# A change to a kernel

A Trainium2 kernel in raw Bass. Each change is traced through the code before it is run; then its result is given, and at the end why.

## The inputs

The reference program's inputs, by name, type and shape:

~~~text
x: float32 [64, 128, 512]
fside_16xSxS_0: float32 [16, 128, 128]
cond_64: float32 [64, 64]
mask_BxS_bk0: bool [64, 128]
mask_BxS_bf1: bool [64, 128]
L0_cond_g_in: float32 [512]
L0_cond_null_attn_bias: float32 [16]
L0_cond_Wq: float32 [512, 1024]
L0_cond_Wkv: float32 [512, 128]
L0_cond_Wo: float32 [1024, 512]
L0_cond_g_out: float32 [512]
L1_cond_g_norm: float32 [512]
L1_cond_Wq: float32 [512, 1024]
L1_cond_Wkv: float32 [512, 128]
L1_cond_q_scale: float32 [64]
L1_cond_k_scale: float32 [64]
L1_cond_null_attn_bias: float32 [16]
L1_cond_w0: float32 [1, 512]
L1_cond_b0: float32 [512]
L1_cond_g0: float32 [512]
L1_cond_w1: float32 [512, 512]
L1_cond_b1: float32 [512]
L1_cond_g1: float32 [512]
L1_cond_w2: float32 [512, 16]
L1_cond_b2: float32 [16]
L1_cond_Wout: float32 [1024, 512]
L1_cond_g_out: float32 [512]
~~~

## The kernel

This version passes the check below. Parts that the changes do not touch are left out, as marked.

~~~python
from contextlib import ExitStack
import concourse.bass as bass
from concourse import mybir
F32 = mybir.dt.float32
F32R = mybir.dt.float32r
U8 = mybir.dt.uint8
ALU = mybir.AluOpType
ACT = mybir.ActivationFunctionType
AX = mybir.AxisListType
P = 128
EPS = 1e-5
NEG = -1e38
# ... lines 13 to 17 left out
        self.layer, self.batch, self.done, self.prev, self.same, self.sdone, self.before, self.side, self.vdone = (
            layer, batch, done, prev, same, sdone, before, side, vdone)
# ... lines 20 to 26 left out
def wait(eng, sem, value):
    if isinstance(value, int) and value <= 0:
        return
    eng.wait_ge(sem, value)
# ... lines 31 to 62 left out
        if u:
            stage(u)
def row(ap, n):
# ... lines 66 to 79 stand in the diff
    INNER = L0["Wq"].shape[1]
    DH = INNER // H
    KC = D // P
    PAIRS = H // 2
    COLS = INNER + 2 * DH
    HG = 6
    QB = [(0, HG * DH), (HG * DH, 2 * HG * DH), (2 * HG * DH, COLS)]
    QH = [(0, HG), (HG, 2 * HG), (2 * HG, H)]
# ... lines 88 to 94 stand in the diff
            return where.enter_context(nc.sbuf_tensor(name, shape, dt))
        def sem(name):
            return ctx.enter_context(nc.semaphore(name))
        psum = ctx.enter_context(nc.psum_tensor("psum", [P, 8, 512], F32))
        Q = [psum[:, b, :] for b in range(3)]
# ... lines 100 to 110 stand in the diff
        null_v_col = sb("null_v_col", [P, 1])
        ident = sb("ident", [P, P])
        eps_col = sb("eps_col", [P, 1])
        root_col = sb("root_col", [P, 1])
        keys = [sb(f"keys{n}", [P, 2, 1 + S]) for n in range(2)]
        xa = sb("xa", [P, D])
        keep = [sb(f"keep{n}", [P, S], U8) for n in range(2)]
        xa_loaded = sem("xa_loaded")
        keep_loaded = [sem(f"keep_loaded{n}") for n in range(2)]
        first_loads = [(xa[:, :], x[0], xa_loaded), (keep[0][:, :], row(keep0[0], S), keep_loaded[0]),
                       (keep[1][:, :], row(keep1[0], S), keep_loaded[1])]
        setup(nc, ctx, null_kv, bias0, L0, L1, first_loads, dict(
            KC=KC, COLS=COLS, INNER=INNER, DH=DH, H=H, D=D, S=S, PAIRS=PAIRS, NG=NG, w_hi=w_hi, w_lo=w_lo, wo_hi=wo_hi, wo_lo=wo_lo,
            bias=bias, g_out=g_out, k_scale=k_scale, null_v=null_v, null_v_col=null_v_col, ident=ident,
            eps_col=eps_col, root_col=root_col, keys=keys, psum=psum))
        x_res = sb("x_res", [P, D])
        x1 = sb("x1", [P, D])
        x1_res = sb("x1_res", [P, D])
        x_out = sb("x_out", [P, D])
        xn = sb("xn", [P, D])
# ... lines 131 to 145 stand in the diff
        mv_in = sb("mv_in", [P, 2])
        rstd_in = sb("rstd_in", [P, 1])
# ... lines 148 to 152 left out
        norm_sq = sb("norm_sq", [P, H + 1])
        norm_ln = sb("norm_ln", [P, H + 1])
        norm_inv = sb("norm_inv", [P, H + 1])
        neg_max = sb("neg_max", [P, NG, 2, 2])
        den = sb("den", [P, NG, 2, 2])
        den_inv = sb("den_inv", [P, NG, 2, 2])
# ... lines 159 to 164 left out
        q_squared = [sem(f"q_squared{n}") for n in range(3)]
        norm_summed = [sem(f"norm_summed{n}") for n in range(3)]
# ... lines 167 to 174 stand in the diff
        pad_started = sem("pad_started")
        pad_neg_done, masked_bias_done = sem("pad_neg_done"), sem("masked_bias_done")
        scores_done = [sem(f"scores_done{n}") for n in range(NG)]
        biased = [sem(f"biased{n}") for n in range(NG)]
        max_done = [sem(f"max_done{n}") for n in range(NG)]
        exp_done = [sem(f"exp_done{n}") for n in range(NG)]
        den_inv_done = [sem(f"den_inv_done{n}") for n in range(NG)]
        probs_done = [sem(f"probs_done{n}") for n in range(NG)]
        pt_done = [sem(f"pt_done{n}") for n in range(NG)]
        pt_copied = [sem(f"pt_copied{n}") for n in range(NG)]
        values_done = [sem(f"values_done{n}") for n in range(2)]
        o_hi_done = [sem(f"o_hi_done{n}") for n in range(2)]
        o_lo_done = [sem(f"o_lo_done{n}") for n in range(2)]
# ... lines 188 to 193 left out
        def _(sp):
            def load_xa(batch):
                sp.dma_start(xa[:, :], x[batch]).then_inc(xa_loaded, 16)
            def load_x_res(batch):
                sp.dma_start(x_res[:, :], x[batch]).then_inc(x_res_loaded, 16)
            def load_keep(layer, batch):
                src = (keep0, keep1)[layer][batch]
# ... lines 201 to 207 stand in the diff
                if u.layer == 0 and not last(u):
                    wait_apart(sp, xn_done, u.done, sp_passed)
                    load_xa(u.batch + 1)
                if not last(u):
                    wait_apart(sp, pad_neg_done, u.done, sp_passed)
                    load_keep(u.layer, u.batch + 1)
            def finish(u):
                wait_apart(sp, layer_done[u.layer], u.sdone, sp_passed)
# ... lines 216 to 218 left out
                else:
                    sp.dma_start(out[u.batch], x_out[:, :]).then_inc(out_stored, 16)
                if (u.layer == 1 and not last(u)) or (u.layer == 0 and isinstance(u.batch, int) and u.batch == 0):
# ... lines 222 to 228 stand in the diff
        def _(pe):
            def transpose_x(u):
                wait(pe, xn_done, u.done)
                wait(pe, keys_ready, u.prev)
                for c in range(KC):
                    t = nc.tensor.transpose(Q[2][:, c * P:(c + 1) * P], xn[:, c * P:(c + 1) * P], ident[:, :])
                t.then_inc(xt_done, 1)
            def project(u, banks):
                for b in banks:
                    if b == 2:
                        wait(pe, x_lo_done, u.done)
                    else:
                        wait(pe, qt_copied[b], u.prev)
                    lo, hi = QB[b]
                    n = 0
                    for xs, ws in ((x_hi, w_hi), (x_hi, w_lo), (x_lo, w_hi)):
                        for c in range(KC):
                            m = nc.tensor.matmul(Q[b][:, 0:hi - lo], xs[:, c * P:(c + 1) * P], ws[u.layer][:, c, lo:hi],
# ... lines 247 to 249 left out
            def transpose_k(u):
                wait(pe, k_ready, u.done)
                wait(pe, q_ready[2], u.done)
                nc.tensor.transpose(Q[2][:, 0:P], k_dup[:, :, :].rearrange("p a d -> p (a d)"), ident[:, :]).then_inc(kt_done, 1)
            def transpose_q(u):
# ... lines 255 to 264 stand in the diff
                    if g == 0:
                        wait(pe, keys_ready, u.done)
                    wait(pe, qt_copied[g // 2], u.done)
                    if g < 2:
# ... lines 269 to 300 stand in the diff
                        wait(pe, o_hi_done[b], u.done)
                    wait(pe, y_read, u.prev)
                if p == 2:
                    for b in range(2):
                        wait(pe, o_lo_done[b], u.done)
                os, ws = ((o_hi, wo_hi), (o_hi, wo_lo), (o_lo, wo_hi))[p]
                for j in range(PAIRS):
                    m = nc.tensor.matmul(Y[:, 0:D], os[:, j * P:(j + 1) * P], ws[u.layer][:, j, :],
# ... lines 309 to 333 left out
        def _(act):
            def root(var, tmp, res, ready, between, finished, u):
                wait(act, ready, u.done)
                nc.scalar.activation(tmp, var, ACT.Ln, bias=eps_col[:, 0:1]).then_inc(between, 1)
                wait(act, between, u.done)
                nc.scalar.activation(res, tmp, ACT.Exp, scale=-0.5).then_inc(finished, 1)
# ... lines 340 to 343 left out
            def split_x(u):
                wait(act, xt_done, u.done)
                nc.scalar.copy(x_hi[:, :], Q[2][:, :]).then_inc(x_hi_done, 1)
            def take_q(u, b):
# ... lines 348 to 351 left out
                nc.scalar.copy(q_sb[:, lo * DH:hi * DH], Q[b][:, 0:(hi - lo) * DH]).then_inc(q_ready[b], 1)
            def square(u, b):
# ... lines 354 to 357 left out
                if b == 2:
                    nc.scalar.activation(k_dup[:, 0, :], Q[2][:, KO:KO + DH], ACT.Square, accum_out=norm_sq[:, H:H + 1])
                nc.scalar.activation(q_sb[:, lo * DH:hi * DH], Q[b][:, 0:(hi - lo) * DH], ACT.Square).then_inc(q_squared[b], 1)
            def inverse_root(u, b):
# ... lines 362 to 368 left out
                nc.scalar.activation(norm_inv[:, lo:hi], norm_ln[:, lo:hi], ACT.Exp, scale=-0.5,
                                     bias=root_col[:, 0:1]).then_inc(norm_inv_done[b], 1)
# ... lines 371 to 395 stand in the diff
                           (part(take_pt, (0, 1)), u), (part(take_q, 0), w), (rstd_of_input, n), (part(take_q, 1), w),
                           (part(take_pt, (2, 3)), u), (take_qt, w), (split_o, u))
            def unit_queries(u, w):
                run_stages((part(inverse_root, 2), w), (part(square, 0), w), (part(square, 1), w), (part(inverse_root, 0), w),
                           (part(take_pt, (0, 1)), u), (part(inverse_root, 1), w), (part(take_pt, (2, 3)), u))
            def late(u, v, w, n):
                run_stages((part(exponential, (0,)), u), (split_x, w), (part(exponential, (1, 2)), u),
                           (part(square, 2), w), (part(exponential, (3,)), u))
                unit_queries(u, w)
                run_stages((rstd_of_input, n), (take_qt, w), (rstd_of_output, v), (split_o, u))
            def meet(u, v, w, n):
                run_stages((part(exponential, (0, 1)), u), (rstd_of_output, v), (part(exponential, (2,)), u),
                           (rstd_of_input, w), (part(exponential, (3,)), u), (split_x, w), (part(square, 2), w))
# ... lines 409 to 412 left out
        def _(dve):
# ... lines 414 to 421 left out
            def normalise(u):
                wait(dve, rstd_in_done, u.done)
                wait(dve, xt_done, u.prev)
                nc.vector.tensor_scalar(xn[:, :], (xa, x1)[u.layer][:, :], mv_in[:, 0:1], rstd_in[:, 0:1], ALU.subtract,
                                        ALU.mult).then_inc(xn_done, 1)
            def split_x(u):
                wait(dve, x_hi_done, u.done)
                nc.vector.tensor_tensor(x_lo[:, :], Q[2][:, :], x_hi[:, :].bitcast(F32), ALU.subtract).then_inc(x_lo_done, 1)
            def take_kv(u):
                kv = Q[2]
                if u.layer == 0:
                    wait(dve, proj_done[2], u.done)
# ... lines 434 to 441 stand in the diff
            def norms(u, b):
                if u.layer == 0:
# ... lines 444 to 446 left out
                nc.vector.tensor_reduce(norm_sq[:, lo:hi], q_sb[:, lo * DH:hi * DH].rearrange("p (h d) -> p h d", d=DH),
                                        AX.X, ALU.add).then_inc(norm_summed[b], 1)
# ... lines 449 to 451 left out
            def unit_q(u, b):
# ... lines 453 to 456 left out
                if b == 2:
                    nc.vector.tensor_scalar(k_dup[:, :, :], Q[2][:, KO:KO + DH].unsqueeze(1).to_broadcast([P, 2, DH]),
                                            norm_inv[:, H:H + 1], None, ALU.mult).then_inc(k_ready, 1)
                nc.vector.tensor_tensor(q_sb[:, lo * DH:hi * DH].rearrange("p (h d) -> p h d", d=DH),
                                        Q[b][:, 0:(hi - lo) * DH].rearrange("p (h d) -> p h d", d=DH),
                                        norm_inv[:, lo:hi].unsqueeze(2).to_broadcast([P, hi - lo, DH]),
                                        ALU.mult).then_inc(q_ready[b], 1)
            def take_kt(u):
                wait(dve, kt_done, u.done)
                for e in range(2):
                    half = slice(e * DH, (e + 1) * DH)
                    t = nc.vector.tensor_scalar(keys[u.layer][half, e, 1:1 + S], Q[2][half, 0:S], k_scale[u.layer][half, 0:1], None, ALU.mult)
                t.then_inc(keys_ready, 1)
            def add_bias(u, groups):
                for g in groups:
# ... lines 472 to 493 stand in the diff
                nc.vector.bn_stats(bn_out[:, :], Y[:, 0:D]).then_inc(bn_out_done, 1)
                wait_apart(dve, bn_out_done, u.done, dve_passed)
# ... lines 496 to 501 left out
                nc.vector.scalar_tensor_tensor(dst[:, :], Y[:, 0:D], mv_out[:, 0:1], g_out[u.layer][:, :], ALU.subtract,
                                               ALU.mult).then_inc(y_read, 1)
            def end_finish(u):
# ... lines 505 to 508 left out
                nc.vector.scalar_tensor_tensor(dst[:, :], dst[:, :], rstd_out[:, 0:1], res[:, :], ALU.mult,
                                               ALU.add).then_inc(layer_done[u.layer], 1)
# ... lines 511 to 527 left out
            def meet(u, v, w, n):
                run_stages((part(add_bias, (0, 1)), u), (part(row_max, (0, 1)), u), (split_o, v), (part(inverse_sum, (0, 1)), u),
                           (start_finish, v), (part(add_bias, (2, 3)), u), (end_finish, v), (input_statistics, w),
                           (part(row_max, (2, 3)), u), (normalise, w), (part(inverse_sum, (2, 3)), u), (split_x, w),
                           (take_kv, w), (part(norms, 2), w), (part(unit_q, 2), w))
# ... lines 533 to 540 stand in the diff
            for n in range(2):
                nc.gpsimd.memset(pad_neg[n][:, 0:1], 0.0).then_inc(pad_started, 1)
            pool.wait_ge(pad_started, 2)
            def mask_bias(u):
                wait(pool, keep_loaded[u.layer], u.sdone * 16)
                wait_apart(pool, masked_bias_done, u.prev, pool_passed)
# ... lines 547 to 567 stand in the diff
            run_units(pool, lambda u: None, slot, slot, slot, NB)
def setup(nc, ctx, null_kv, bias0, L0, L1, first_loads, v):
    KC, COLS, INNER, DH, H, D, S, PAIRS, NG = (v[n] for n in ("KC", "COLS", "INNER", "DH", "H", "D", "S", "PAIRS", "NG"))
    w_hi, w_lo, wo_hi, wo_lo, bias, g_out, k_scale, keys = (
        v[n] for n in ("w_hi", "w_lo", "wo_hi", "wo_lo", "bias", "g_out", "k_scale", "keys"))
    null_v, null_v_col, ident, eps_col, root_col, psum = (
        v[n] for n in ("null_v", "null_v_col", "ident", "eps_col", "root_col", "psum"))
    layers = (L0, L1)
    diagonals = nc.dram_tensor("diagonals", [H, 2 * S], F32, kind="Internal").ap()
    with ExitStack() as scratch:
        def sb(name, shape, dt=F32):
            return scratch.enter_context(nc.sbuf_tensor(name, shape, dt))
        def sem(name):
            return ctx.enter_context(nc.semaphore(name))
# ... lines 582 to 584 left out
        null_k = sb("null_k", [P, DH])
        null_k_col = sb("null_k_col", [P, 1])
        null_bias = [sb(f"null_bias{n}", [P, H]) for n in range(2)]
        scale_col = sb("scale_col", [P, 2])
        nk_sq = sb("nk_sq", [P, DH])
        nk = sb("nk", [P, 4])
        rows = sb("rows", [P, 5, D])
        h = sb("h", [P, D])
        sig = sb("sig", [P, D])
        h_t = sb("h_t", [P, D])
        w1 = sb("w1", [P, KC, D])
        w2 = sb("w2", [P, KC, H])
        b2 = sb("b2", [P, H])
        bn = sb("bn", [P, 6])
        mv = sb("mv", [P, 2])
        rs = sb("rs", [P, 2])
# ... lines 601 to 606 stand in the diff
            sem(n) for n in ("null_loaded", "gain_loaded", "rest_loaded", "rows_loaded", "w1_loaded"))
        raw_loaded = [sem(f"raw_loaded{n}") for n in range(RAW)]
# ... lines 609 to 614 stand in the diff
        diag_loaded = [sem(f"diag_loaded{c}") for c in range(NG)]
        halves = [slice(e * DH, (e + 1) * DH) for e in range(2)]
        null_loads = [(null_k[:, :], row(null_kv[0], DH))]
        for half in halves:
            null_loads += [(null_k_col[half, :], null_kv[0].unsqueeze(1)), (null_v_col[half, :], null_kv[1].unsqueeze(1)),
                           (scale_col[half, 0:1], L1["q_scale"].unsqueeze(1)), (scale_col[half, 1:2], L1["k_scale"].unsqueeze(1))]
        gain_loads = [(g_in[n][:, :], L["g_in"].rearrange("(c p) -> p c", p=P)) for n, L in enumerate(layers)]
# ... lines 622 to 632 stand in the diff
        pieces = [("in", n, c) for n in range(2) for c in range(KC)] + [("out", n, c) for n in range(2) for c in range(PAIRS // 2)]
        IN = 2 * KC
        lo_engine = ["pool" if kind == "out" and c % 2 else "dve" for kind, n, c in pieces[:-1]] + ["dve"]
        def split_piece(i):
# ... lines 637 to 641 left out
            return slot[:, 0:2 * D], flat(wo_hi), flat(wo_lo)
        def wait_piece(eng, i):
            eng.wait_ge(raw_loaded[i % RAW], 32 * (i // RAW + 1))
        def wait_lo(eng, i):
            eng.wait_ge(lo_done[lo_engine[i]], sum(e == lo_engine[i] for e in lo_engine[:i + 1]))
        order = []
        between = [0, 0, 0, 0, 3, 1, 0, 1, 1, 0]
        for phase, count in enumerate(between):
            order += [("piece", None)] * count + [("phase", phase)]
        order += [("piece", None)] * (len(pieces) - sum(between))
# ... lines 652 to 656 left out
        with nc.Block() as program:
            marks = {}
            @program.vector
            def _(dve):
                V = nc.vector
# ... lines 662 to 667 left out
                def low_part(i):
# ... lines 669 to 673 left out
                    if kind == "in":
                        V.scalar_tensor_tensor(lo, src, g_in[n][:, c:c + 1], hi.bitcast(F32), ALU.mult,
                                               ALU.subtract).then_inc(lo_done["dve"], 1)
                    else:
                        V.tensor_tensor(lo, src, hi.bitcast(F32), ALU.subtract).then_inc(lo_done["dve"], 1)
# ... lines 679 to 702 left out
                def last_layer():
                    dve.wait_ge(pe_step, 4)
                    step(V.tensor_tensor(diag_sb[:, :], psum[:, 1, 0:H], b2[:, :], ALU.add), "diagonals")
                def diagonals_transposed():
                    dve.wait_ge(pe_step, 5)
                    V.tensor_copy(diag_t[:, :], psum[0:H, 2, 0:S]).then_inc(diag_computed, 1)
# ... lines 709 to 711 left out
                step(V.memset(keys[0][:, :, :], 0.0))
                step(V.memset(keys[1][:, :, :], 0.0))
                step(V.memset(eps_col[:, :], EPS))
                step(V.memset(root_col[:, :], LN_NORM_ROOT))
                step(V.memset(k_scale[0][:, :], DH ** -0.5))
                dve.wait_ge(null_loaded, 16 * len(null_loads))
                step(V.tensor_tensor(nk_sq[:, :], null_k[:, :], null_k[:, :], ALU.mult))
                step(V.tensor_reduce(nk[:, 0:1], nk_sq[:, :], AX.X, ALU.add))
                step(V.tensor_scalar(nk[:, 1:2], nk[:, 0:1], NORM_FLOOR, None, ALU.max), "null key's norm")
                step(V.scalar_tensor_tensor(k_scale[1][:, :], scale_col[:, 0:1], 8.0, scale_col[:, 1:2], ALU.mult, ALU.mult))
                for e, half in enumerate(halves):
                    step(V.tensor_tensor(keys[0][half, e, 0:1], null_k_col[half, :], k_scale[0][half, :], ALU.mult))
                dve.wait_ge(act_step, 2)
# ... lines 725 to 740 stand in the diff
            @program.sync
            def _(sp):
                start(sp, null_loads, null_loaded)
                for i, (kind, n, c) in enumerate(pieces):
                    if i == 5:
                        start(sp, w1_loads, w1_loaded)
                    if i == IN:
                        start(sp, rest_loads, rest_loaded)
                    if i >= RAW:
                        wait_lo(sp, i - RAW)
                    L, slot, loaded = layers[n], i % RAW, raw_loaded[i % RAW]
                    if kind == "in":
                        sp.dma_start(raw[:, slot, 0:INNER], L["Wq"][c * P:(c + 1) * P, :]).then_inc(loaded, 16)
                        sp.dma_start(raw[:, slot, INNER:INNER + 2 * DH], L["Wkv"][c * P:(c + 1) * P, :]).then_inc(loaded, 16)
                    else:
                        for k in range(2):
                            j = 2 * c + k
                            sp.dma_start(raw[:, slot, k * D:(k + 1) * D], L["Wo"][j * P:(j + 1) * P, :]).then_inc(loaded, 16)
                for dst, src, loaded in first_loads:
                    sp.dma_start(dst, src).then_inc(loaded, 16)
            @program.scalar
            def _(act):
# ... lines 763 to 771 left out
                def high_part(i):
# ... lines 773 to 775 left out
                    if i == 0:
                        act.wait_ge(gain_loaded, 16 * len(gain_loads))
                    if kind == "in":
                        nc.scalar.mul(hi, src, g_in[n][:, c:c + 1]).then_inc(hi_done, 1)
                    else:
                        nc.scalar.copy(hi, src).then_inc(hi_done, 1)
                def rstd(layer):
                    step(f"statistics {layer}", lambda: nc.scalar.activation(rs[:, 0:1], mv[:, 1:2], ACT.Ln, bias=eps_col[:, 0:1]))
                    step(f"statistics {layer}", lambda: nc.scalar.activation(rs[:, 1:2], rs[:, 0:1], ACT.Exp, scale=-0.5))
                def exponential(layer):
                    step(f"normed {layer}", lambda: nc.scalar.activation(sig[:, :], h[:, :], ACT.Exp, scale=-1.0))
                def store_diagonals():
                    act.wait_ge(diag_computed, 1)
                    act.dma_start(diagonals[:, 0:S], diag_t[:, :]).then_inc(diag_stored, 16)
                    act.wait_ge(neg_tile_done, 1)
                    act.dma_start(diagonals[:, S:2 * S], neg_tile[:, :]).then_inc(diag_stored, 16)
# ... lines 792 to 794 left out
                step("null key's norm", lambda: nc.scalar.activation(nk[:, 3:4], nk[:, 2:3], ACT.Exp, scale=-0.5, bias=root_col[:, 0:1]))
                for what, k in order:
# ... lines 797 to 799 left out
                        continue
                    high_part(k)
# ... lines 802 to 815 stand in the diff
                               allow_small_or_imprecise_dtypes=True).then_inc(pos_done, 1)
                nc.gpsimd.memset(neg_tile[:, :], NEG).then_inc(neg_tile_done, 1)
                nc.gpsimd.memset(ident[:, :], 0.0).then_inc(ident_zero, 1)
                pool.wait_ge(ident_zero, 1)
# ... lines 820 to 842 stand in the diff
                        pool.wait_ge(hi_done, i + 1)
                        nc.gpsimd.tensor_tensor(lo, src, hi.bitcast(F32), ALU.subtract).then_inc(lo_done["pool"], 1)
            @program.tensor
            def _(pe):
                pe.wait_ge(ident_done, 1)
                def transposed_h(layer):
                    pe.wait_ge(dve_step, marks[f"silu {layer}"])
                    for c in range(KC):
                        t = nc.tensor.transpose(psum[:, 0, c * P:(c + 1) * P], h[:, c * P:(c + 1) * P], ident[:, :])
# ... lines 852 to 855 left out
                for c in range(KC):
                    m = nc.tensor.matmul(psum[:, 1, :], h_t[:, c * P:(c + 1) * P], w1[:, c, :], start=(c == 0), stop=(c == KC - 1))
# ... lines 858 to 860 left out
                for c in range(KC):
                    m = nc.tensor.matmul(psum[:, 1, 0:H], h_t[:, c * P:(c + 1) * P], w2[:, c, :], start=(c == 0), stop=(c == KC - 1))
                m.then_inc(pe_step, 1)
# ... lines 864 to 873 stand in the diff
       "q_scale": "q_scale", "k_scale": "k_scale", "w0": "w0", "b0": "b0", "g0": "g0", "w1": "w1", "b1": "b1", "g1": "g1",
       "w2": "w2", "b2": "b2"}
def kernel(**inputs):
# ... lines 877 to 883 left out
    def give(name):
# ... lines 885 to 888 left out
        return nc.dram_tensor(f"in_{name}_dram", a.shape, _mybir.dt.from_np(a.dtype), kind="ExternalInput").ap()
    x, bias0, null_kv, keep0, keep1 = (give(n) for n in _COMMON)
# ... lines 891 to 896 left out
~~~

## The check

Each version is built for the chip and then run in the instruction-level simulator with its race detector on. The run must end, and the outputs must be finite and agree with the reference within bounds. A version can fail by a data race, a semaphore race, a deadlock, NaN or inf, wrong values, a read of memory that it has not written, or a refusal by the build. The simulator fills memory that was never written with NaN and refuses most reads of bytes that still belong to an earlier tile.

## Change 1, to the kernel above

~~~diff
--- before.py
+++ after.py
@@ -66,14 +66,20 @@
     return ap.unsqueeze(0).to_broadcast([P, n])
 def part(stage, *args):
     return lambda u: stage(u, *args)
-HALF = 64
-WIDTH = (1 + HALF, 1 + 2 * HALF)
-AT = (0, 2 * WIDTH[0])
-ROW = 2 * (WIDTH[0] + WIDTH[1])
-def block(ap, b):
-    return ap[..., AT[b]:AT[b] + 2 * WIDTH[b]].rearrange("... (e w) -> ... e w", w=WIDTH[b])
-def by_block(ap, b):
-    return ap[:, :].rearrange("p (c b i) -> p b c i", b=2, i=HALF)[:, b, :, :]
+R = 32
+BLOCKS = 4
+WIDTH = [1 + R * (b + 1) for b in range(BLOCKS)]
+GROUPS = ((3, 1), (2, 0))
+GROUP_ROW = [2 * sum(WIDTH[b] for b in blocks) for blocks in GROUPS]
+GROUP_AT = (0, GROUP_ROW[0])
+ROW = sum(GROUP_ROW)
+AT = {3: 0, 1: 2 * WIDTH[3], 2: GROUP_AT[1], 0: GROUP_AT[1] + 2 * WIDTH[2]}
+def block(ap, b, base=0):
+    return ap[..., AT[b] - base:AT[b] - base + 2 * WIDTH[b]].rearrange("... (e w) -> ... e w", w=WIDTH[b])
+def group(ap, g):
+    return ap[:, g // 2, GROUP_AT[g % 2]:GROUP_AT[g % 2] + GROUP_ROW[g % 2]]
+def by_block(ap, h):
+    return ap[:, :].rearrange("p (m h i) -> p h m i", h=2, i=R)[:, h, :, :]
 def build(nc, x, bias0, null_kv, keep0, keep1, L0, L1, out):
     NB, S, D = x.shape
     H = bias0.shape[0]
@@ -88,7 +94,7 @@
     Q2 = 2 * HG * DH
     KO, VO = INNER - Q2, INNER - Q2 + DH
     NG = 4
-    assert S == P and DH == HALF and H == 4 * NG and D == 512
+    assert S == P == BLOCKS * R and DH == 64 and H == 4 * NG and D == 512
     ctx = ExitStack()
     with ctx:
         def sb(name, shape, dt=F32, where=ctx):
@@ -100,11 +106,12 @@
         SP = [psum[:, 3 + b, :] for b in range(2)]
         O = [psum[:, 5 + b, :] for b in range(2)]
         Y = psum[:, 7, :]
+        TILES = ((0, 1, 2), (3, 4))
         w_hi = [sb(f"w_hi{n}", [P, KC, COLS], F32R) for n in range(2)]
         w_lo = [sb(f"w_lo{n}", [P, KC, COLS], F32R) for n in range(2)]
         wo_hi = [sb(f"wo_hi{n}", [P, PAIRS, D], F32R) for n in range(2)]
         wo_lo = [sb(f"wo_lo{n}", [P, PAIRS, D], F32R) for n in range(2)]
-        bias = [sb(f"bias{n}", [P, NG, ROW]) for n in range(2)]
+        bias = [sb(f"bias{n}", [P, 2, ROW]) for n in range(2)]
         g_out = [sb(f"g_out{n}", [P, D]) for n in range(2)]
         k_scale = [sb(f"k_scale{n}", [P, 1]) for n in range(2)]
         null_v = sb("null_v", [P, DH])
@@ -131,15 +138,15 @@
         x_hi = sb("x_hi", [P, D], F32R)
         x_lo = sb("x_lo", [P, D], F32R)
         q_sb = sb("q_sb", [P, INNER])
-        q_t = sb("q_t", [P, NG, 2, P])
+        q_t = sb("q_t", [P, 2, BLOCKS, P])
         k_dup = sb("k_dup", [P, 2, DH])
         v_diff = [sb(f"v_diff{n}", [P, DH]) for n in range(2)]
-        v_pair = [sb(f"v_pair{n}", [P, 2, DH]) for n in range(2)]
-        masked_bias = [sb(f"masked_bias{n}", [P, NG, ROW]) for n in range(2)]
+        v_part = [sb(f"v_part{n}", [P, 4, DH]) for n in range(2)]
+        masked_bias = [sb(f"masked_bias{n}", [P, 2, ROW]) for n in range(2)]
         pad_neg = [sb(f"pad_neg{n}", [P, 1 + S]) for n in range(2)]
-        probs = sb("probs", [P, NG, ROW])
-        weights = sb("weights", [P, NG, 3, P])
-        probs_t = sb("probs_t", [P, NG, 3, P])
+        probs = sb("probs", [P, 2, ROW])
+        weights = sb("weights", [P, 2, 5, P])
+        probs_t = sb("probs_t", [P, 2, 5, P])
         o_hi = sb("o_hi", [P, PAIRS * P], F32R)
         o_lo = sb("o_lo", [P, PAIRS * P], F32R)
         bn_in = sb("bn_in", [P, 6])
@@ -167,8 +174,8 @@
         norm_floored = [sem(f"norm_floored{n}") for n in range(3)]
         norm_ln_done = [sem(f"norm_ln_done{n}") for n in range(3)]
         norm_inv_done = [sem(f"norm_inv_done{n}") for n in range(3)]
-        v_pair_zeroed, v_pair_ready = sem("v_pair_zeroed"), sem("v_pair_ready")
-        v_pair_loaded = [sem(f"v_pair_loaded{n}") for n in range(2)]
+        v_part_zeroed, v_part_ready = sem("v_part_zeroed"), sem("v_part_ready")
+        v_part_loaded = [sem(f"v_part_loaded{n}") for n in range(2)]
         v_ready, k_ready, kt_done, keys_ready = (sem(n) for n in ("v_ready", "k_ready", "kt_done", "keys_ready"))
         qt_done = [sem(f"qt_done{n}") for n in range(2)]
         qt_copied = [sem(f"qt_copied{n}") for n in range(2)]
@@ -201,7 +208,8 @@
                 sp.dma_start(keep[layer][:, :], row(src, S)).then_inc(keep_loaded[layer], 16)
             def copy_v(u):
                 wait_apart(sp, v_ready, u.done, sp_passed)
-                sp.dma_start(v_pair[u.side][DH:P, 1, :], v_diff[u.side][0:DH, :]).then_inc(v_pair_loaded[u.side], 16)
+                sp.dma_start(v_part[u.side][3 * R:P, 1, :], v_diff[u.side][0:R, :]).then_inc(v_part_loaded[u.side], 16)
+                sp.dma_start(v_part[u.side][DH:P, 3, :], v_diff[u.side][0:DH, :]).then_inc(v_part_loaded[u.side], 16)
             def last(u):
                 return isinstance(u.batch, int) and u.batch == NB - 1
             def load_next(u):
@@ -222,7 +230,7 @@
                     sp.dma_start(x1_res[:, :], x1[:, :]).then_inc(x1_copied, 16)
             def slot(u, v, w, n):
                 run_stages((load_next, w), (copy_v, w), (finish, v))
-            sp.wait_ge(v_pair_zeroed, 2)
+            sp.wait_ge(v_part_zeroed, 2)
             run_units(sp, lambda u: load_x_res(u.batch), slot, slot, slot, NB)
             sp.wait_ge(out_stored, 16 * NB)
         @program.tensor
@@ -255,10 +263,10 @@
                 for half in range(2):
                     wait(pe, q_ready[2 * half], u.done)
                     wait(pe, q_ready[1], u.done)
-                    rows = Q[half].rearrange("p (g b t i) -> p g b t i", g=2, b=2, t=2)
+                    rows = Q[half].rearrange("p (b t i) -> p b t i", b=BLOCKS, t=4)
                     for j in range(4):
                         q = (4 * half + j) * P
-                        tr = nc.tensor.transpose(rows[:, j // 2, :, j % 2, :], q_sb[:, q:q + P], ident[:, :])
+                        tr = nc.tensor.transpose(rows[:, :, j, :], q_sb[:, q:q + P], ident[:, :])
                     tr.then_inc(qt_done[half], 1)
             def scores(u, groups):
                 for g in groups:
@@ -269,32 +277,36 @@
                         wait(pe, pt_copied[g + 2], u.prev)
                     else:
                         wait(pe, biased[g - 2], u.done)
-                    for b in range(2):
-                        m = nc.tensor.matmul(block(SP[g % 2], b), q_t[:, g, b, :],
+                    for b in GROUPS[g % 2]:
+                        m = nc.tensor.matmul(block(SP[g % 2], b, GROUP_AT[g % 2]), q_t[:, g // 2, b, :],
                                              keys[u.layer][:, :, 0:WIDTH[b]], start=True, stop=True)
                     m.then_inc(scores_done[g], 1)
             def transpose_p(u, groups):
                 for g in groups:
                     wait(pe, probs_done[g], u.done)
                     wait(pe, biased[g + 2] if g < 2 else pt_copied[g - 2], u.done)
-                    for k in range(3):
-                        t = nc.tensor.transpose(SP[g % 2][:, k * P:(k + 1) * P], weights[:, g, k, :], ident[:, :])
+                    for k, tile in enumerate(TILES[g % 2]):
+                        t = nc.tensor.transpose(SP[g % 2][:, k * P:(k + 1) * P], weights[:, g // 2, tile, :], ident[:, :])
                     t.then_inc(pt_done[g], 1)
             def values(u):
-                for b in (1, 0):
-                    if b == 1:
+                full = v_diff[u.side][:, :]
+                part_of = lambda k: v_part[u.side][:, k, :]
+                banks = (((1, ((full, 0), (full, 1))), (0, ((part_of(2), 2), (part_of(3), 2)))),
+                         ((1, ((part_of(0), 3), (part_of(0), 4))), (0, ((part_of(1), 3), (part_of(1), 4)))))
+                for f in range(2):
+                    if f == 0:
                         wait(pe, v_ready, u.done)
                         for g in range(NG):
                             wait(pe, pt_copied[g], u.done)
-                    else:
-                        wait(pe, v_pair_ready, u.done)
-                        wait(pe, v_pair_loaded[u.side], u.vdone * 16)
-                    wait(pe, o_lo_done[b], u.prev)
-                    for e in range(2):
-                        v = v_diff[u.side][:, :] if b == 1 else v_pair[u.side][:, e, :]
-                        m = nc.tensor.matmul(O[b][e * DH:(e + 1) * DH, :], v, probs_t[:, :, e if b == 1 else 2, :],
-                                             start=True, stop=True)
-                    m.then_inc(values_done[b], 1)
+                        wait(pe, v_part_ready, u.done)
+                        wait(pe, v_part_loaded[u.side], u.vdone * 32)
+                    wait(pe, o_lo_done[f], u.prev)
+                    for k, heads in banks[f]:
+                        for e, (v, tile) in enumerate(heads):
+                            o = O[f][e * DH:(e + 1) * DH, :].rearrange("p (c k i) -> p k c i", k=2, i=R)[:, k, :, :]
+                            m = nc.tensor.matmul(o, v, probs_t[:, :, tile, :].rearrange("p g (t i) -> p g t i", i=R),
+                                                 start=True, stop=True)
+                    m.then_inc(values_done[f], 1)
             def project_out(u, p):
                 if p == 0:
                     for b in range(2):
@@ -371,25 +383,27 @@
             def take_qt(u):
                 for half in range(2):
                     wait(act, qt_done[half], u.done)
-                    nc.scalar.copy(q_t[:, 2 * half:2 * half + 2, :, :],
-                                   Q[half].rearrange("p (g b m) -> p g b m", g=2, b=2)).then_inc(qt_copied[half], 1)
+                    nc.scalar.copy(q_t[:, half, :, :],
+                                   Q[half].rearrange("p (b m) -> p b m", b=BLOCKS)).then_inc(qt_copied[half], 1)
             def exponential(u, groups):
                 for g in groups:
                     wait(act, max_done[g], u.done)
-                    for b in (1, 0):
+                    for k, b in enumerate(GROUPS[g % 2]):
                         for e in range(2):
-                            s = block(probs[:, g, :], b)[:, e, :]
-                            x_ = nc.scalar.activation(s, s, ACT.Exp, bias=neg_max[:, g, b, e:e + 1], accum_out=den[:, g, b, e:e + 1])
+                            s = block(probs[:, g // 2, :], b)[:, e, :]
+                            x_ = nc.scalar.activation(s, s, ACT.Exp, bias=neg_max[:, g, k, e:e + 1], accum_out=den[:, g, k, e:e + 1])
                     x_.then_inc(exp_done[g], 1)
             def take_pt(u, groups):
                 for g in groups:
                     wait(act, pt_done[g], u.done)
-                    nc.scalar.copy(probs_t[:, g, :, :], SP[g % 2][:, 0:3 * P].rearrange("p (k i) -> p k i", k=3)).then_inc(pt_copied[g], 1)
+                    n = len(TILES[g % 2])
+                    nc.scalar.copy(probs_t[:, g // 2, TILES[g % 2][0]:TILES[g % 2][0] + n, :],
+                                   SP[g % 2][:, 0:n * P].rearrange("p (k i) -> p k i", k=n)).then_inc(pt_copied[g], 1)
             def split_o(u):
-                for b in (1, 0):
-                    wait(act, values_done[b], u.done)
-                    nc.scalar.activation(by_block(o_hi, b), O[b].rearrange("p (c i) -> p c i", i=HALF), ACT.Identity,
-                                         bias=null_v_col[:, 0:1]).then_inc(o_hi_done[b], 1)
+                for f in range(2):
+                    wait(act, values_done[f], u.done)
+                    nc.scalar.activation(by_block(o_hi, 1 - f), O[f].rearrange("p (m i) -> p m i", i=R), ACT.Identity,
+                                         bias=null_v_col[:, 0:1]).then_inc(o_hi_done[f], 1)
             def early(u, v, w, n):
                 run_stages((part(exponential, (0,)), u), (split_x, w), (part(exponential, (1, 2)), u),
                            (rstd_of_output, v), (part(exponential, (3,)), u),
@@ -434,8 +448,9 @@
                 else:
                     wait(dve, q_squared[2], u.sdone)
                 nc.vector.tensor_tensor(v_diff[u.side][:, :], kv[:, VO:VO + DH], null_v[:, :], ALU.subtract).then_inc(v_ready, 1)
-                nc.vector.tensor_tensor(v_pair[u.side][0:DH, 0, :], kv[0:DH, VO:VO + DH], null_v[0:DH, :],
-                                        ALU.subtract).then_inc(v_pair_ready, 1)
+                nc.vector.tensor_tensor(v_part[u.side][0:3 * R, 0, :], kv[0:3 * R, VO:VO + DH], null_v[0:3 * R, :], ALU.subtract)
+                nc.vector.tensor_tensor(v_part[u.side][0:DH, 2, :], kv[0:DH, VO:VO + DH], null_v[0:DH, :],
+                                        ALU.subtract).then_inc(v_part_ready, 1)
                 if u.layer == 0:
                     nc.vector.tensor_copy(k_dup[:, :, :], kv[:, KO:KO + DH].unsqueeze(1).to_broadcast([P, 2, DH])).then_inc(k_ready, 1)
                     nc.vector.tensor_copy(q_sb[:, Q2:INNER], kv[:, 0:INNER - Q2]).then_inc(q_ready[2], 1)
@@ -472,22 +487,23 @@
                     if g == 0:
                         wait(dve, masked_bias_done, u.done)
                     wait(dve, scores_done[g], u.done)
-                    nc.vector.tensor_tensor(probs[:, g, :], SP[g % 2][:, 0:ROW], masked_bias[u.layer][:, g, :], ALU.add).then_inc(biased[g], 1)
+                    nc.vector.tensor_tensor(group(probs, g), SP[g % 2][:, 0:GROUP_ROW[g % 2]], group(masked_bias[u.layer], g), ALU.add).then_inc(biased[g], 1)
             def row_max(u, groups):
                 for g in groups:
                     wait(dve, biased[g], u.done)
-                    for b in range(2):
-                        m = nc.vector.tensor_reduce(neg_max[:, g, b, :], block(probs[:, g, :], b), AX.X, ALU.max, negate=True)
+                    for k, b in enumerate(GROUPS[g % 2]):
+                        m = nc.vector.tensor_reduce(neg_max[:, g, k, :], block(probs[:, g // 2, :], b), AX.X, ALU.max, negate=True)
                     m.then_inc(max_done[g], 1)
             def inverse_sum(u, groups):
                 for g in groups:
                     wait(dve, exp_done[g], u.done)
                     nc.vector.reciprocal(den_inv[:, g, :, :], den[:, g, :, :]).then_inc(den_inv_done[g], 1)
             def split_o(u):
-                for b in (1, 0):
-                    wait(dve, o_hi_done[b], u.done)
-                    nc.vector.scalar_tensor_tensor(by_block(o_lo, b), O[b].rearrange("p (c i) -> p c i", i=HALF), null_v_col[:, 0:1],
-                                                   by_block(o_hi, b).bitcast(F32), ALU.add, ALU.subtract).then_inc(o_lo_done[b], 1)
+                for f in range(2):
+                    wait(dve, o_hi_done[f], u.done)
+                    nc.vector.scalar_tensor_tensor(by_block(o_lo, 1 - f), O[f].rearrange("p (m i) -> p m i", i=R),
+                                                   null_v_col[:, 0:1], by_block(o_hi, 1 - f).bitcast(F32), ALU.add,
+                                                   ALU.subtract).then_inc(o_lo_done[f], 1)
             def start_finish(u):
                 dst = (x1, x_out)[u.layer]
                 wait(dve, y_done, u.done)
@@ -533,8 +549,8 @@
                 unit_queries(w)
                 run_stages((take_kt, w), (input_statistics, n), (normalise, n))
             for n in range(2):
-                nc.vector.memset(v_pair[n][:, :, :], 0.0).then_inc(v_pair_zeroed, 1)
-            dve.wait_ge(v_pair_zeroed, 2)
+                nc.vector.memset(v_part[n][:, :, :], 0.0).then_inc(v_part_zeroed, 1)
+            dve.wait_ge(v_part_zeroed, 2)
             run_units(dve, begin, early, late, meet, NB)
         @program.gpsimd
         def _(pool):
@@ -547,21 +563,21 @@
                 nc.gpsimd.tensor_scalar(pad_neg[u.layer][:, 1:1 + S], keep[u.layer][:, :], -NEG, NEG, ALU.mult, ALU.add).then_inc(pad_neg_done, 1)
                 wait(pool, biased[NG - 1], u.before)
                 wait(pool, pad_neg_done, u.done)
-                for b in (1, 0):
-                    for half in range(2):
-                        gs = slice(2 * half, 2 * half + 2)
-                        m = nc.gpsimd.tensor_tensor(block(masked_bias[u.layer][:, gs, :], b), block(bias[u.layer][:, gs, :], b),
-                                                    pad_neg[u.layer][:, 0:WIDTH[b]].unsqueeze(1).unsqueeze(1).to_broadcast([P, 2, 2, WIDTH[b]]),
-                                                    ALU.add)
+                for b in (3, 1, 2, 0):
+                    m = nc.gpsimd.tensor_tensor(block(masked_bias[u.layer], b), block(bias[u.layer], b),
+                                                pad_neg[u.layer][:, 0:WIDTH[b]].unsqueeze(1).unsqueeze(1).to_broadcast([P, 2, 2, WIDTH[b]]),
+                                                ALU.add)
                 m.then_inc(masked_bias_done, 1)
             def divide(u, groups):
                 for g in groups:
                     wait(pool, den_inv_done[g], u.done)
-                    for b in (1, 0):
-                        n = HALF * (b + 1)
-                        w = weights[:, g, 0:2, :] if b == 1 else weights[:, g, 2, :].rearrange("p (e k) -> p e k", e=2)
-                        m = nc.gpsimd.tensor_tensor(w, block(probs[:, g, :], b)[:, :, 1:1 + n],
-                                                    den_inv[:, g, b, :].unsqueeze(2).to_broadcast([P, 2, n]), ALU.mult)
+                    tiles = weights[:, g // 2, :, :]
+                    places = {3: tiles[:, 0:2, :], 1: tiles[:, 2, :].rearrange("p (e k) -> p e k", e=2),
+                              2: tiles[:, 3:5, 0:3 * R], 0: tiles[:, 3:5, 3 * R:P]}
+                    for k, b in enumerate(GROUPS[g % 2]):
+                        n = R * (b + 1)
+                        m = nc.gpsimd.tensor_tensor(places[b], block(probs[:, g // 2, :], b)[:, :, 1:1 + n],
+                                                    den_inv[:, g, k, :].unsqueeze(2).to_broadcast([P, 2, n]), ALU.mult)
                     m.then_inc(probs_done[g], 1)
             def slot(u, v, w, n):
                 run_stages((part(divide, (0, 1)), u), (mask_bias, w), (part(divide, (2, 3)), u))
@@ -601,6 +617,7 @@
         pos = sb("pos", [P, 1])
         neg_tile = sb("neg_tile", [H, S])
         flip = sb("flip", [P, P])
+        later = sb("later", [P, R])
         diag_sb = sb("diag_sb", [P, H])
         diag_t = sb("diag_t", [H, S])
         null_loaded, gain_loaded, rest_loaded, rows_loaded, w1_loaded = (
@@ -609,6 +626,7 @@
         hi_done = sem("hi_done")
         lo_done = {"dve": sem("lo_done_dve"), "pool": sem("lo_done_pool")}
         ident_zero, ident_done, flip_step, flip_done = sem("ident_zero"), sem("ident_done"), sem("flip_step"), sem("flip_done")
+        later_step = sem("later_step")
         pos_done, neg_tile_done, causal_done, null_placed = sem("pos_done"), sem("neg_tile_done"), sem("causal_done"), sem("null_placed")
         dve_step, act_step, pe_step = sem("dve_step"), sem("act_step"), sem("pe_step")
         diag_computed, diag_stored, flipped = (sem(n) for n in ("diag_computed", "diag_stored", "flipped"))
@@ -622,11 +640,12 @@
         gain_loads += [(null_bias[n][:, :], row(L["null_bias"], H)) for n, L in enumerate(layers)]
         rest_loads = [(null_v[:, :], row(null_kv[1], DH))]
         rest_loads += [(g_out[n][:, :], row(L["g_out"], D)) for n, L in enumerate(layers)]
-        for g in range(NG):
-            for t in range(2):
-                for b in range(2):
-                    heads = bias0[4 * g + 2 * t:4 * g + 2 * t + 2, b * HALF:(b + 1) * HALF, 0:(b + 1) * HALF]
-                    rest_loads += [(block(bias[0][halves[t], g, :], b)[:, :, 1:], heads.rearrange("e q k -> q e k"))]
+        strips = [slice(t * R, (t + 1) * R) for t in range(4)]
+        for t in range(4):
+            for c in range(2):
+                for b in range(BLOCKS):
+                    heads = bias0[8 * c + 2 * t:8 * c + 2 * t + 2, b * R:(b + 1) * R, 0:(b + 1) * R]
+                    rest_loads += [(block(bias[0][strips[t], c, :], b)[:, :, 1:], heads.rearrange("e q k -> q e k"))]
         rows_loads = [(rows[:, n, :], row(L1[k], D)) for n, k in enumerate(("w0", "b0", "g0", "b1", "g1"))]
         w1_loads = [(w1[:, :, :], L1["w1"].rearrange("(c p) n -> p c n", p=P)),
                     (w2[:, :, :], L1["w2"].rearrange("(c p) n -> p c n", p=P)), (b2[:, :], row(L1["b2"], H))]
@@ -725,16 +744,19 @@
                 step(V.tensor_tensor(null_k_col[:, :], null_k_col[:, :], nk[:, 3:4], ALU.mult))
                 for e, half in enumerate(halves):
                     step(V.tensor_tensor(keys[1][half, e, 0:1], null_k_col[half, :], k_scale[1][half, :], ALU.mult))
-                dve.wait_ge(gain_loaded, 16 * len(gain_loads))
-                for n in range(2):
-                    for t, half in enumerate(halves):
-                        for b in range(2):
-                            V.tensor_copy(block(bias[n][half, :, :], b)[:, :, :, 0],
-                                          null_bias[n][half, :].rearrange("p (g t e) -> p g t e", t=2, e=2)[:, :, t, :]
-                                          ).then_inc(null_placed, 1)
+                def place_null_biases():
+                    dve.wait_ge(gain_loaded, 16 * len(gain_loads))
+                    for n in range(2):
+                        for t, strip in enumerate(strips):
+                            for b in range(BLOCKS):
+                                V.tensor_copy(block(bias[n][strip, :, :], b)[:, :, :, 0],
+                                              null_bias[n][strip, :].rearrange("p (c t e) -> p c t e", t=4, e=2)[:, :, t, :]
+                                              ).then_inc(null_placed, 1)
                 for what, k in order:
                     if what == "phase":
                         phases[k]()
+                        if k == 3:
+                            place_null_biases()
                     elif k > 0:
                         low_part(k - 1)
                 low_part(len(pieces) - 1)
@@ -802,14 +824,15 @@
                     if k == sum(between) + 1:
                         act.wait_ge(diag_stored, 32)
                         for g in range(NG):
-                            for t in range(2):
-                                for b in range(2):
-                                    act.dma_start(block(bias[1][halves[t], g, :], b)[:, :, 1:],
-                                                  bass.AP(diagonals.tensor, (4 * g + 2 * t) * 2 * S + (1 - b) * HALF,
-                                                          [[1, HALF], [2 * S, 2], [1, HALF * (b + 1)]])).then_inc(diag_loaded[g], 16)
+                            c = g // 2
+                            for t in range(4):
+                                for b in GROUPS[g % 2]:
+                                    act.dma_start(block(bias[1][strips[t], c, :], b)[:, :, 1:],
+                                                  bass.AP(diagonals.tensor, (8 * c + 2 * t) * 2 * S + (BLOCKS - 1 - b) * R,
+                                                          [[1, R], [2 * S, 2], [1, R * (b + 1)]])).then_inc(diag_loaded[g], 16)
                 for g in range(NG):
                     act.wait_ge(flipped, g + 1)
-                    nc.scalar.copy(bias[1][:, g, :], psum[:, 3 + g, 0:ROW])
+                    nc.scalar.copy(group(bias[1], g), psum[:, 3 + g, 0:GROUP_ROW[g % 2]])
             @program.gpsimd
             def _(pool):
                 nc.gpsimd.iota(pos[:, :], pattern=[[0, 1]], base=S - 1, channel_multiplier=-1,
@@ -820,23 +843,24 @@
                 nc.gpsimd.affine_select(out=ident[:, :], in_=ident[:, :], compare_op=ALU.not_equal, fill=1.0, base=0,
                                         pattern=[[-1, P]], channel_multiplier=1).then_inc(ident_done, 1)
                 nc.gpsimd.memset(flip[:, :], 0.0).then_inc(flip_step, 1)
-                for t in range(2):
+                for t, strip in enumerate(strips):
                     pool.wait_ge(flip_step, t + 1)
-                    nc.gpsimd.affine_select(out=flip[:, :], in_=flip[:, :], compare_op=ALU.not_equal, fill=1.0,
-                                            base=1 - HALF - 2 * HALF * t, pattern=[[1, P]], channel_multiplier=1
-                                            ).then_inc((flip_step, flip_done)[t], 1)
+                    nc.gpsimd.affine_select(out=flip[strip, :], in_=flip[strip, :], compare_op=ALU.not_equal, fill=1.0,
+                                            base=1 - R - R * t, pattern=[[1, P]], channel_multiplier=1
+                                            ).then_inc(flip_step if t < 3 else flip_done, 1)
+                pool.wait_ge(flip_done, 1)
+                nc.gpsimd.memset(later[:, :], 0.0).then_inc(later_step, 1)
+                for t, strip in enumerate(strips):
+                    pool.wait_ge(later_step, t + 1)
+                    nc.gpsimd.affine_select(out=later[strip, :], in_=later[strip, :], compare_op=ALU.is_ge, fill=NEG, base=0,
+                                            pattern=[[-1, R]], channel_multiplier=1).then_inc(later_step, 1)
                 pool.wait_ge(rest_loaded, 16 * len(rest_loads))
-                pool.wait_ge(flip_done, 1)
-                selected = 0
-                for half in halves:
-                    for b in range(2):
-                        for e in range(2):
-                            pool.wait_ge(causal_done, selected) if selected else None
-                            selected += 1
-                            square = block(bias[0][half, :, :], b)[:, :, e, 1 + b * HALF:]
-                            nc.gpsimd.affine_select(out=square, in_=square, compare_op=ALU.is_ge, fill=NEG, base=0,
-                                                    pattern=[[0, NG], [-1, HALF]], channel_multiplier=1).then_inc(causal_done, 1)
-                pool.wait_ge(causal_done, selected)
+                pool.wait_ge(later_step, 5)
+                for b in range(BLOCKS):
+                    square = block(bias[0], b)[:, :, :, 1 + b * R:]
+                    nc.gpsimd.tensor_tensor(square, square, later[:, :].unsqueeze(1).unsqueeze(1).to_broadcast([P, 2, 2, R]),
+                                            ALU.add).then_inc(causal_done, 1)
+                pool.wait_ge(causal_done, BLOCKS)
                 for i, engine in enumerate(lo_engine):
                     if engine == "pool":
                         src, hi, lo = split_piece(i)
@@ -864,10 +888,10 @@
                 pe.wait_ge(dve_step, marks["diagonals"])
                 nc.tensor.transpose(psum[0:H, 2, 0:S], diag_sb[:, :], ident[:, :]).then_inc(pe_step, 1)
                 pe.wait_ge(flip_done, 1)
-                pe.wait_ge(null_placed, 8)
+                pe.wait_ge(null_placed, 2 * 4 * BLOCKS)
                 for g in range(NG):
-                    pe.wait_ge(diag_loaded[g], 16 * 4)
-                    nc.tensor.matmul(psum[:, 3 + g, 0:ROW], flip[:, :], bias[1][:, g, :], start=True, stop=True).then_inc(flipped, 1)
+                    pe.wait_ge(diag_loaded[g], 16 * 8)
+                    nc.tensor.matmul(psum[:, 3 + g, 0:GROUP_ROW[g % 2]], flip[:, :], group(bias[1], g), start=True, stop=True).then_inc(flipped, 1)
 _COMMON = ["x", "fside_16xSxS_0", "cond_64", "mask_BxS_bk0", "mask_BxS_bf1"]
 _L0 = {"g_in": "g_in", "null_bias": "null_attn_bias", "Wq": "Wq", "Wkv": "Wkv", "Wo": "Wo", "g_out": "g_out"}
 _L1 = {"g_in": "g_norm", "null_bias": "null_attn_bias", "Wq": "Wq", "Wkv": "Wkv", "Wo": "Wout", "g_out": "g_out",
~~~

### Trace

1. Hunks in order.
 - Helpers: `R=32`, `BLOCKS=4`, `WIDTH`, `GROUPS`, `AT`, `group`, and a new `by_block`.
 - Buffers: `bias`, `masked_bias`, `probs` become `[P,2,ROW]`; `weights`, `probs_t` become `[P,2,5,P]`; `q_t` is `[P,2,4,P]`; `v_pair` becomes `v_part` `[P,4,DH]` with renamed semaphores.
 - SP: two copies per unit into `v_part`.
 - PE: `transpose_q`, `scores`, `transpose_p`, `values`.
 - ACT: `take_qt`, `exponential`, `take_pt`, `split_o`.
 - DVE: `take_kv`, `add_bias`, `row_max`, `split_o`.
 - Pool: `mask_bias`, `divide`.
 - Setup: bias loads by strip, `later`, moved null-bias placing, diagonal loads, `flip`, and the flip matmul.

2. Numbers. `WIDTH` is 33, 65, 97, 129. `GROUP_ROW` is 2·(129+65)=388 and 2·(97+33)=260; `ROW`=648. `AT`: block 3 at 0, 1 at 258, 2 at 388, 0 at 582, ending at 648. The blocks tile the row with no gap. In a bank, with the base removed, group 0 uses 0 and 258, group 1 uses 0 and 194; both fit 512 fp32. Per partition `bias` falls from 1552 to 1296 floats, `weights` from 1536 to 1280, and `v_part` grows by 128 per side. SBUF use shrinks overall; `later` adds 128 bytes.

3. Query layout. `rows[:, :, j, :]` puts query 32b+i of pair 4·half+j at column 128b+32j+i of `Q[half]`. `take_qt` keeps that order, so the stationary `q_t[:, g // 2, b, :]` gives output partition 32t+i for heads 8c+2t+e. Contracting with `keys[u.layer][:, :, 0:WIDTH[b]]`, whose two halves sit in separate e columns, gives [128, 2, W]. The layer 0 load uses `bias0[8 * c + 2 * t:...]` with rows 32b on strip t: same heads, same queries.

4. Do the two scores matmuls of one bank spoil each other? Both have `start=True, stop=True` on disjoint columns. The Trainium skill's PSUM page says `first_mm` clears bits, not data; neither group adds later. `add_bias` reads 388 or 260 columns, exactly those written.

5. Bank turnover. Scores of g=0,1 need `pt_copied[g + 2]` of the previous unit; g=2,3 need `biased[g-2]`. `transpose_p` waits `biased[g + 2]` or `pt_copied[g - 2]`. These are unchanged, and the bank is still `SP[g % 2]`.

6. Softmax. `neg_max`, `den`, `den_inv` are now indexed by k, the place in `GROUPS[g % 2]`. `row_max`, `exponential` and `divide` all enumerate that tuple, so the indices agree. `places`: block 3 fills tiles 0 and 1; block 1 fills tile 2 as 64+64; block 2 fills columns 0:96 of tiles 3, 4 and block 0 columns 96:128. Every column that PE transposes is therefore written, with one `probs_done[g]` after the second write. Pool cores work on fixed 16-partition shares, and that instruction's completion joins all eight, so the earlier share on each core is done too.

7. Values operands. Tile 2 has e=0 keys on partitions 0:64 and e=1 on 64:128. `v_part` 2 holds v[0:64] at 0:64; part 3 gets it by DMA at `DH:P`. Part 0 holds v[0:96]; part 1 holds v[0:32] at 96:128. The remainder is zero from the memset, awaited by SP and DVE through `v_part_zeroed`. So f=0 gives blocks 3 (k=1) and 1 (k=0), f=1 gives 2 and 0: the block is 2k+1-f.

8. Values output. `o` has shape [64,8,32] at step 64; the moving side is [P,2,4,32] with pair 4g+t. Both have 256 elements in the same order. Ranks differ, as they did when a [64,512] output met a [P,4,128] operand, so element count rather than rank governs. The next `start=True` for k=0 hits the same bank and quadrants but other columns, and again only clears bits. `split_o` reads m=2c+k; `by_block(o_hi, 1 - f)` puts it at column 64m+32(1-f)=128c+32(2k+1-f). That is query block 2k+1-f of pair c, as `project_out` needs.

9. `v_part_loaded`: two DMAs, 16 each, per unit on its side, and PE waits `u.vdone * 32`, the full sum; neither DMA can stand in for the other. Does waiting before f=0 deadlock? `copy_v` needs only `v_ready` from DVE and earlier SP work, none of which needs `values_done` of that unit; the old code waited on the same load directly afterwards. `v_part_ready` is on the second DVE write. VectorE is strict FIFO and its next instruction starts after the pipe empties, so the first write precedes it; the reuse waits on v_diff are not altered. Part 0 begins at partition 0 for 96 partitions, all three operands aligned.

10. Setup flip. For strip t the zero of 1-32-32t+p+i is i=32t+31-p, with p counted from the strip. That local counting is implied by the old per-half causal select with `base=0` on both halves. `flip_step` runs 1,2,3,4, then `flip_done`=1. `later_step` runs 1 to 5, and Pool waits 5.

11. Causal. `later` is 0 for p≥k, else NEG. Adding it to `1 + b*R:` (32 columns) yields about -1e38; with the pad -2e38, still finite in fp32. Four `causal_done` increments, wait 4. `pool.wait_ge(rest_loaded, 16 * len(rest_loads))` counts 35 loads by length.

12. Layer 1 diagonals. The element is m=(3-b)·32+i'+k; its distance is 127-m=31+32b-i'-k, and after the flip i'=31-i it is 32b+i-k. The greatest m is 158, inside the 256 row; m≥128 reads NEG. Per g there are 4 strips × 2 blocks = 8 DMAs, wait 128. `null_placed` gets 2·4·4=32, wait 32.

13. Moved wait. `dve.wait_ge(gain_loaded...)` now sits after phase 3. Does `low_part` read `g_in` earlier? `between` has zeros for phases 0 to 3, so the first piece follows phase 3; the wait still comes first. The bodies of some phases are left out; `g_in` belongs to the pieces.

14. Handles. `block(masked_bias[u.layer], b)` and `block(bias[0], b)` index a tensor handle with an Ellipsis, where an AP was passed before. Handle indexing returns an AP view for ordinary slices; Ellipsis on a handle is not shown in the printed lines. The resulting [P,2,2,W] shape equals the old Pool operand's rank.

15. Weighing. Layout, counts and ordering all agree, and no certain fault was found. The riskiest new access is PE's read of `v_part` parts written by DVE and two DMAs, closed by `wait(pe, v_part_loaded[u.side], u.vdone * 32)` with `v_part_ready`. A remaining doubt is a build refusal over the handle indexing. The forecast is a pass.

Verdict before the run: it passes the check (chance of passing: 83 in 100).

### Result

The version passed the check. It also gave the right result on a Trainium2 chip.

## Why change 1 passed

A near version failed with a data race:

~~~text
RaceCondition: Serialization hazard (Pool instruction with Q7 core 0 writing SBUF partitions 96-111 then Pool instruction with Q7 core 6 writing SBUF partitions 96-111): the earlier instruction is Pool instruction #14 and engine Pool is only synchronized with Pool instructions through #13 when the current instruction issues; two Q7 cores both reading, or both writing, the same 16 SBUF partitions at the same time can corrupt data and hang the Pool engine (seen on trn2 hardware). Make the Pool engine wait for the earlier instruction's completion before it issues the current one.
Earlier instruction:
[cut]
~~~

From that version to this one:

~~~diff
--- before.py
+++ after.py
@@ -849,4 +849,5 @@
                                             base=1 - R - R * t, pattern=[[1, P]], channel_multiplier=1
                                             ).then_inc(flip_step if t < 3 else flip_done, 1)
+                pool.wait_ge(flip_done, 1)
                 nc.gpsimd.memset(later[:, :], 0.0).then_inc(later_step, 1)
                 for t, strip in enumerate(strips):
@@ -855,5 +856,4 @@
                                             pattern=[[-1, R]], channel_multiplier=1).then_inc(later_step, 1)
                 pool.wait_ge(rest_loaded, 16 * len(rest_loads))
-                pool.wait_ge(flip_done, 1)
                 pool.wait_ge(later_step, 5)
                 for b in range(BLOCKS):
~~~

The easiest place to break is Pool setup. The last `flip` select now writes `flip[strip, :]`, which starts at partition 96; the message counts Q7 cores from there, so core 0 writes partitions 96-111. The next Pool write, `nc.gpsimd.memset(later[:, :], 0.0)`, starts at partition 0 and gives 96-111 to core 6. That the two tiles differ does not help: the message objects to two cores on the same 16 partitions.

`pool.wait_ge(flip_done, 1)` before that memset keeps it right, since only the last select increments `flip_done`. The near version had this wait only after the `later` work, so Pool was "only synchronized with Pool instructions through #13" when it issued the memset; the message names no tensor, but only the strip-3 selects of `flip` and `later` start at partition 96, and `pool.wait_ge(later_step, 5)` follows the second, so #14 is the strip-3 select of `flip`.

The other crossings have waits: `flip_step` and `later_step` between strips, and `pool.wait_ge(later_step, 5)` before the full-height adds. In the earlier kernel both `flip` selects covered all partitions, so the cores matched, and the half-height `causal_done` selects waited for each other.

The deciding rule comes from the message; the Trainium skill adds that consecutive Pool instructions are not a barrier between the cores.

The trace in hindsight. The forecast was right, but the trace never reached the Pool core hazard; it named `v_part` as the riskiest access. Step 10 counted `flip_step` and `later_step` correctly without asking what orders the last `flip` select before the `later` memset.

Step 6 is false: "Pool cores work on fixed 16-partition shares". Cores count from the operand's start, so strip 3 puts core 0 on 96-111; its own operands start at 0, so its conclusion stands. Step 9 is false as stated: "its next instruction starts after the pipe empties"; the Trainium skill says a next op that is not held starts earlier.

Step 13 rested partly on left-out phase bodies, step 14 on unshown handle indexing. The pass settles the build doubt about Ellipsis.

To carry over. When Pool instructions change from full height to strips starting at other partitions, check for a completion wait between neighbours that put different Q7 cores on the same 16 partitions, even when they touch different tiles.
